# A change to a kernel

A Trainium2 kernel in Tile for eight cores. Each change is traced through the code before it is run; then its result is given, and at the end why.

## The inputs

From the reference program:

~~~python
kernel_name = 'mk_prb_d1_jaxref_r4_c800f6'
_drawn_inputs = setup_float32
def setup_float32(seed: int=0):
    np.random.seed(seed)
    _w = jnp.asarray
    def _L0_attn_setup():
        import jax, jax.numpy as jnp
        import numpy as np
        B, S, D = (2, 512, 256)
        N_HEADS, N_KV_HEADS = (16, 4)
        HEAD_DIM = D // N_HEADS
        KV_GROUPS = N_HEADS // N_KV_HEADS
        ROPE_BASE = 10000.0
        def _apply_rope(t, cos, sin):
            t1, t2 = jnp.split(t, 2, axis=-1)
            return jnp.concatenate([t1 * cos - t2 * sin, t1 * sin + t2 * cos], axis=-1)
        key = jax.random.key(0)
        ks = jax.random.split(key, 5)
        s = 0.02
        return {'x': jax.random.normal(ks[0], (B, S, D), dtype=jnp.float32), 'wq': jax.random.normal(ks[1], (D, D), dtype=jnp.float32) * s, 'wk': jax.random.normal(ks[2], (D, N_KV_HEADS * HEAD_DIM), dtype=jnp.float32) * s, 'wv': jax.random.normal(ks[3], (D, N_KV_HEADS * HEAD_DIM), dtype=jnp.float32) * s, 'wo': jax.random.normal(ks[4], (D, D), dtype=jnp.float32) * s}
    _L0_attn_in = _L0_attn_setup()
    def _L0_ffn_setup():
        import jax, jax.numpy as jnp
        import numpy as np
        B, N, D = (4, 512, 256)
        SPARSITY = 0.01
        key = jax.random.key(0)
        k1, k2, k3 = jax.random.split(key, 3)
        x = jax.random.normal(k1, (B, N, D), dtype=jnp.float32)
        spatial = jax.random.normal(k2, (D, D), dtype=jnp.float32) * 0.02
        freq = jnp.fft.fft(spatial, axis=-1)
        k = int(D * SPARSITY)
        mag = jnp.abs(freq)
        kth = jax.lax.top_k(mag, k)[0][:, -1:]
        w_sparse = jnp.where(mag >= kth, freq, 0.0 + 0j)
        bias = jax.random.normal(k3, (D,), dtype=jnp.float32) * 0.01
        return {'x': x, 'w_freq_real': jnp.real(w_sparse).astype(jnp.float32), 'w_freq_imag': jnp.imag(w_sparse).astype(jnp.float32), 'bias': bias}
    _L0_ffn_in = _L0_ffn_setup()
    _d = {'L0_attn_x': _L0_attn_in['x'], 'L0_attn_wq': _L0_attn_in['wq'], 'L0_attn_wk': _L0_attn_in['wk'], 'L0_attn_wv': _L0_attn_in['wv'], 'L0_attn_wo': _L0_attn_in['wo'], 'L0_ffn_w_freq_real': _L0_ffn_in['w_freq_real'], 'L0_ffn_w_freq_imag': _L0_ffn_in['w_freq_imag'], 'L0_ffn_bias': _L0_ffn_in['bias']}
    _x0 = _d['L0_attn_x']
    _d['L0_attn_x'] = jax.random.normal(jax.random.fold_in(jax.random.key(0), 1), (2, 2048, 256), dtype=_x0.dtype)
    del _x0
    return _d
def setup_float32(seed=0):
    import zlib
    import numpy as np
    out = dict(_drawn_inputs(seed))
    spreads = {}
    factors = {'L0_attn_wq': 8.0,
     'L0_attn_wk': 8.0,
     'L0_attn_wv': 8.0,
     'L0_attn_wo': 8.0,
     'L0_ffn_bias': 27.383}
    for name, (base, spread) in spreads.items():
        noise = np.random.default_rng([zlib.crc32(name.encode()), seed]).standard_normal(out[name].shape)
        drawn = base * np.exp(spread * noise) if base else spread * noise
        out[name] = jnp.asarray(drawn.astype(out[name].dtype))
    for name, factor in factors.items():
        out[name] = (out[name] * factor).astype(out[name].dtype)
    return out
def setup_inputs():
    return {k: jnp.asarray(v).astype(jnp.bfloat16) for k, v in setup_float32(0).items()}
~~~

## The kernel

This version passes the check below.

~~~python
import numpy as np
import ml_dtypes
from concourse import bass, mybir
F32 = mybir.dt.float32
BF = mybir.dt.bfloat16
HF = mybir.dt.float16
ACT = mybir.ActivationFunctionType
ALU = mybir.AluOpType
SHIFT = 12.0
NEG = -1e37
LOW, HIGH = 1e-30, 1e30
def input_shard_spec():
    return {"L0_attn_x": ("core_a", None, None)}
def _tables():
    S = 2048
    d = np.arange(32)
    inv = 1.0 / 10000.0 ** (np.arange(8) / 8.0)
    pos = np.arange(S)
    cs = np.zeros((128, S))
    for kv in range(4):
        for dd in range(16):
            a = pos * inv[dd % 8]
            cs[kv * 32 + dd] = np.cos(a)
            cs[kv * 32 + 16 + dd] = np.sin(a) * (1.0 if dd < 8 else -1.0)
    csq = np.stack([cs[:, j::4] for j in range(4)])
    n = np.arange(256)
    ang = 2 * np.pi * np.outer(n, n) / 256.0
    dft = np.stack([np.cos(ang), np.sin(ang), -np.sin(ang)])
    p = np.arange(128)
    i = np.arange(32)
    mask = np.stack([(4 * i[None, :] + j >= p[:, None]) for j in range(4)]).astype(np.float32)
    half = np.array([0, 1, 1, 0])[(p % 32) // 8]
    dup = (
        (p[:, None] // 32 == p[None, :] // 32)
        & (p[:, None] % 8 == p[None, :] % 8)
        & (half[:, None] == half[None, :])
    ).astype(np.float32)
    ident = np.eye(128)
    sel = np.zeros((128, 4))
    for kv in range(4):
        sel[kv * 32 + 16, kv] = 1.0
    b = lambda a: np.ascontiguousarray(a.astype(ml_dtypes.bfloat16))
    h = lambda a: np.ascontiguousarray(a.astype(np.float16))
    small = np.concatenate([dup, ident, cs[:, 0:512]], axis=1)
    selg = np.zeros((128, 4, 16))
    selr = np.zeros((128, 4, 128))
    for g in range(4):
        for kv in range(4):
            selg[kv * 32 + 16, g, 4 * g + kv] = 1.0
            selr[4 * g + kv, g, kv * 32 : kv * 32 + 32] = 1.0
    smallb = np.concatenate([ident, sel, selg.reshape(128, 64), selr.reshape(128, 512)], axis=1)
    k = np.arange(512)
    back = np.stack([np.concatenate([p[:, None] - 4 * p[None, :] - j, k[None, :] - 4 * p[:, None] - j], axis=1) for j in range(4)])
    pick = (np.arange(32)[:, None] % 16 == np.arange(16)[None, :]).astype(np.float32)
    return h(cs), h(np.concatenate([csq, mask], axis=2)), b(dft), h(small), b(smallb), h(back), b(pick)
def kernel(tc, ins, outs):
    nc = tc.nc
    out = outs[0]
    x = ins["L0_attn_x"]
    cs_np, csq_np, dft_np, small_np, smallb_np, back_np, pick_np = _tables()
    cs_d = nc.inline_tensor(cs_np, name="cs_tab")
    csq_d = nc.inline_tensor(csq_np, name="csq_tab")
    dft_d = nc.inline_tensor(dft_np, name="dft_tab")
    small_d = nc.inline_tensor(small_np, name="small_tab")
    smallb_d = nc.inline_tensor(smallb_np, name="smallb_tab")
    back_d = nc.inline_tensor(back_np, name="back_tab")
    pick_d = nc.inline_tensor(pick_np, name="pick_tab")
    j = nc.scalar.partition_id() % 4
    NG = 3
    QA, QB = 64, 96
    groups = [list(range(8))]
    with tc.sbuf_pool(name="const", bufs=1) as cp, tc.sbuf_pool(name="work", bufs=3) as wp, tc.sbuf_pool(
        name="pt", bufs=5
    ) as pp, tc.psum_pool(name="ps", bufs=2) as ps, tc.psum_pool(name="pacc", bufs=1) as pa, tc.psum_pool(
        name="pmisc", bufs=1
    ) as pm:
        ET = mybir.EngineType
        sched = tc.manual_schedule(engines={ET.PE, ET.Activation, ET.DVE, ET.Pool, ET.SP})
        sched.__enter__()
        xt = cp.tile([128, 16, 256], BF, name="xt")
        xv = x[0].rearrange("(t p) d -> p t d", p=128)
        small = cp.tile([128, 768], HF, name="small")
        smallb = cp.tile([128, 708], BF, name="smallb")
        wq = cp.tile([128, 2, 256], BF, name="wq")
        wk = cp.tile([128, 2, 64], BF, name="wk")
        wv = cp.tile([128, 2, 64], BF, name="wv")
        cs = cp.tile([128, 1536], HF, name="cs")
        csqm = cp.tile([128, 544], HF, name="csqm")
        csq, mask = csqm[:, 0:512], csqm[:, 512:544]
        xo = cp.tile([128, 4, 256], BF, name="xo")
        bias = cp.tile([1, 256], BF, name="bias")
        ones = cp.tile([1, 128], BF, name="ones")
        dft = cp.tile([128, 3, 2, 256], BF, name="dft")
        wf = cp.tile([128, 2, 2, 256], BF, name="wf")
        vaug = cp.tile([128, 16, 4, 32], BF, name="vaug")
        woe = cp.tile([128, 4, 256], BF, name="woe")
        nsh = cp.tile([128, 1], F32, name="nsh")
        mhalf = cp.tile([128, 4], F32, name="mhalf")
        warm = cp.tile([128, 1], F32, name="warm")
        wz = cp.tile([128, 512], BF, name="wz")
        rall = cp.tile([128, 128], BF, name="rall")
        bad = cp.tile([128, 128], BF, name="bad")
        onesc = cp.tile([128, 1], BF, name="onesc")
        flag = cp.tile([1, 8], F32, name="flag")
        flags = cp.tile([1, 8, 8], F32, name="flags")
        xov = x[0].rearrange("(c i j) d -> i c j d", j=4, i=128)
        def load_xo(c0, c1):
            nc.scalar.dma_start(
                out=xo[:, c0:c1],
                in_=xov[:, c0:c1, bass.ds(j, 1), :].rearrange("i c a d -> i c (a d)"),
            )
        load_xo(0, 1)
        nc.sync.dma_start(out=xt[:, 0:2, :], in_=xv[:, 0:2, :])
        nc.sync.dma_start(out=xt[:, 2:4, :], in_=xv[:, 2:4, :])
        nc.sync.dma_start(out=wq[:], in_=ins["L0_attn_wq"].rearrange("(k p) n -> p k n", p=128))
        nc.sync.dma_start(out=wk[:], in_=ins["L0_attn_wk"].rearrange("(k p) n -> p k n", p=128))
        nc.sync.dma_start(out=small[:], in_=small_d[:, :])
        nc.gpsimd.memset(nsh[:], -SHIFT)
        nc.scalar.activation(warm[:], nsh[:], ACT.Exp, scale=0.0)
        nc.scalar.dma_start(out=csqm[:], in_=csq_d[bass.ds(j, 1), :, :].rearrange("a p n -> p (a n)"))
        nc.sync.dma_start(out=wv[:], in_=ins["L0_attn_wv"].rearrange("(k p) n -> p k n", p=128))
        load_xo(1, 4)
        for c in range(1, 4):
            nc.sync.dma_start(out=xt[:, 4 * c : 4 * c + 4, :], in_=xv[:, 4 * c : 4 * c + 4, :])
        nc.sync.dma_start(out=cs[:], in_=cs_d[:, 512:2048])
        nc.sync.dma_start(out=smallb[:], in_=smallb_d[:, :])
        for a in range(3):
            nc.sync.dma_start(out=dft[:, a], in_=dft_d[a].rearrange("(k p) n -> p k n", p=128))
        nc.sync.dma_start(out=wf[:, 0], in_=ins["L0_ffn_w_freq_real"].rearrange("(k p) n -> p k n", p=128))
        nc.sync.dma_start(out=wf[:, 1], in_=ins["L0_ffn_w_freq_imag"].rearrange("(k p) n -> p k n", p=128))
        nc.sync.dma_start(out=bias[:], in_=ins["L0_ffn_bias"].rearrange("(a n) -> a n", a=1))
        nc.gpsimd.memset(wz[:], 0.0)
        nc.gpsimd.memset(mhalf[:], -0.5)
        nc.gpsimd.memset(ones[:], 1.0)
        nc.gpsimd.memset(rall[:], 1.0)
        nc.gpsimd.memset(onesc[:], 1.0)
        nc.gpsimd.memset(flag[:], 0.0)
        nc.vector.memset(vaug[:, :, :, 16:32], 1.0)
        wps = ps.tile([128, NG, 512], F32, name="S")
        for i in range(10):
            nc.tensor.matmul(wps[:, 0], lhsT=wz[:, 0:128], rhs=wz[:], start=True, stop=True)
        dup = small[:, 0:128]
        ident = small[:, 128:256]
        cs0 = small[:, 256:768]
        identb = smallb[:, 0:128]
        sel = smallb[:, 128:132]
        selg = smallb[:, 132:196].rearrange("p (g h) -> p g h", g=4)
        selr = smallb[0:16, 196:708].rearrange("p (g m) -> p g m", g=4)
        wke = cp.tile([128, 2, 4, 2, 16], BF, name="wke")
        wqe = cp.tile([128, 2, 16, 2, 16], BF, name="wqe")
        def wdup(dst, src, n):
            for k in range(2):
                nc.scalar.copy(
                    dst[:, k],
                    src[:, k].rearrange("p (h d) -> p h d", d=16).unsqueeze(2).broadcast_to([128, n, 2, 16]),
                )
        xnT = cp.tile([128, 2, 2048], HF, name="xnT")
        xnTo = cp.tile([128, 2, 512], HF, name="xnTo")
        KT = cp.tile([128, 2048], HF, name="KT")
        QT = cp.tile([128, 4, 4, 128], HF, name="QT")
        M = cp.tile([128, 2, 256], BF, name="M")
        base = cp.tile([128, 4, 256], F32, name="base")
        mv = cp.tile([128, 20, 2], F32, name="mv")
        rstd = cp.tile([128, 20], F32, name="rstd")
        def rows(t):
            return xt[:, t, :] if t < 16 else xo[:, t - 16, :]
        def bstats(ts):
            prev = None
            for t in ts:
                st = wp.tile([128, 6], F32, name="st", bufs=8)
                nc.vector.bn_stats(st[:], rows(t))
                if prev is not None:
                    nc.vector.bn_aggr(mv[:, prev[0], :], prev[1][:])
                prev = (t, st)
            nc.vector.bn_aggr(mv[:, prev[0], :], prev[1][:])
        def rsq(t0, n):
            ve = wp.tile([128, 4], F32, name="ve", bufs=4)
            nc.vector.tensor_scalar(
                out=ve[:, 0:n], in0=mv[:, t0 : t0 + n, 1], scalar1=1e-5, scalar2=None, op0=ALU.add
            )
            nc.gpsimd.tensor_tensor(out=rstd[:, t0 : t0 + n], in0=ve[:, 0:n], in1=mhalf[:, 0:n], op=ALU.pow)
        def xnorm(t):
            xn = wp.tile([128, 256], HF, name="xn", bufs=8)
            nc.vector.tensor_scalar(
                out=xn[:],
                in0=rows(t),
                scalar1=mv[:, t, 0:1],
                scalar2=rstd[:, t : t + 1],
                op0=ALU.subtract,
                op1=ALU.mult,
            )
            return xn
        def tpose(tp, tt, xn):
            for k in range(2):
                nc.tensor.transpose(tp[:, k, tt * 128 : tt * 128 + 128], xn[:, k * 128 : k * 128 + 128], ident)
        def kmm(kp, cols):
            for k in range(2):
                nc.tensor.matmul(
                    kp, lhsT=wke[:, k].rearrange("p h r d -> p (h r d)"), rhs=xnT[:, k, cols], start=k == 0, stop=k == 1
                )
        def qmm(qp, c, gs):
            for g in gs:
                for k in range(2):
                    nc.tensor.matmul(
                        qp[:, g, :],
                        lhsT=wqe[:, k, 4 * g : 4 * g + 4].rearrange("p h r d -> p (h r d)"),
                        rhs=xnTo[:, k, 128 * c : 128 * c + 128],
                        start=k == 0,
                        stop=k == 1,
                    )
        def qrope(qp, c, g0, n):
            nc.vector.tensor_tensor(
                out=QT[:, c, g0 : g0 + n],
                in0=qp[:, g0 : g0 + n],
                in1=csq[:, 128 * c : 128 * c + 128].unsqueeze(1).broadcast_to([128, n, 128]),
                op=ALU.mult,
            )
        def p_st(ts):
            def go():
                bstats(ts)
                rsq(ts[0], len(ts))
            return go
        xns = {}
        def p_xn(ts):
            def go():
                for t in ts:
                    xns[t] = xnorm(t)
            return go
        def p_T(c):
            def go():
                tp = pm.tile([128, 2, 512], HF, name="misc")
                for tt in range(4):
                    tpose(tp, tt, xns[4 * c + tt])
                nc.vector.tensor_copy(xnT[:, :, 512 * c : 512 * c + 512], tp[:])
            return go
        def p_TO(c0, n):
            def go():
                tp = pm.tile([128, 2, 128 * n], HF, name="misc")
                for tt in range(n):
                    tpose(tp, tt, xns[16 + c0 + tt])
                nc.vector.tensor_copy(xnTo[:, :, 128 * c0 : 128 * (c0 + n)], tp[:])
            return go
        kas = {}
        def p_K(c):
            def go():
                cols = slice(512 * c, 512 * c + 512)
                kp = pm.tile([128, 512], F32, name="misc")
                kmm(kp[:], cols)
                ka = wp.tile([128, 512], HF, name="ka")
                nc.vector.tensor_tensor(out=ka[:], in0=kp[:], in1=cs[:, 512 * c - 512 : 512 * c], op=ALU.mult)
                kas[c] = ka
            return go
        def p_D(c):
            def go():
                kd = pm.tile([128, 512], F32, name="misc")
                nc.tensor.matmul(kd[:], lhsT=dup, rhs=kas[c][:], start=True, stop=True)
                nc.vector.tensor_copy(KT[:, 512 * c : 512 * c + 512], kd[:])
            return go
        def p_Q(c):
            def go():
                qp = pm.tile([128, 4, 128], F32, name="misc")
                qmm(qp, c, range(4))
                qrope(qp, c, 0, 4)
            return go
        def vmm(c):
            vp = pm.tile([128, 4, 64], F32, name="misc")
            for tt in range(4):
                for k in range(2):
                    nc.tensor.matmul(
                        vp[:, tt, :],
                        lhsT=xnT[:, k, 512 * c + 128 * tt : 512 * c + 128 * tt + 128],
                        rhs=wv[:, k, :],
                        start=k == 0,
                        stop=k == 1,
                    )
            def done():
                nc.vector.tensor_copy(
                    vaug[:, 4 * c : 4 * c + 4, :, 0:16], vp[:].rearrange("p t (h d) -> p t h d", d=16)
                )
            return vp, done
        def p_V(c):
            return lambda: vmm(c)[1]()
        ka0 = wp.tile([128, 512], HF, name="ka")
        def krope0(kp, cols):
            nc.vector.tensor_tensor(out=ka0[:, cols], in0=kp, in1=cs0[:, cols], op=ALU.mult)
        wdup(wqe, wq, 16)
        wdup(wke, wk, 4)
        T0, T1, TB = slice(0, 128), slice(128, 256), slice(256, 512)
        bstats((0, 1))
        rsq(0, 2)
        bstats((16,))
        rsq(16, 1)
        tp0 = pm.tile([128, 2, 128], HF, name="misc")
        x0 = xnorm(0)
        tpose(tp0, 0, x0)
        nc.scalar.copy(xnT[:, :, T0], tp0[:])
        bstats((2,))
        tpo = pa.tile([128, 2, 128], HF, name="acc")
        xo0 = xnorm(16)
        tpose(tpo, 0, xo0)
        nc.scalar.copy(xnTo[:, :, 0:128], tpo[:])
        x1 = xnorm(1)
        kp0 = pm.tile([128, 128], F32, name="misc")
        kmm(kp0[:], T0)
        krope0(kp0[:], T0)
        bstats((3,))
        rsq(2, 2)
        qp0 = pa.tile([128, 4, 128], F32, name="acc")
        qmm(qp0, 0, range(4))
        kd0 = pm.tile([128, 128], F32, name="misc")
        nc.tensor.matmul(kd0[:], lhsT=dup, rhs=ka0[:, T0], start=True, stop=True)
        nc.scalar.copy(KT[:, T0], kd0[:])
        qrope(qp0, 0, 0, 4)
        tp1 = pm.tile([128, 2, 128], HF, name="misc")
        tpose(tp1, 0, x1)
        nc.scalar.copy(xnT[:, :, T1], tp1[:])
        def first_b():
            tpb = pm.tile([128, 2, 256], HF, name="misc")
            kp1 = pa.tile([128, 128], F32, name="acc")
            kmm(kp1[:], T1)
            x2 = xnorm(2)
            tpose(tpb, 0, x2)
            krope0(kp1[:], T1)
            kd1 = pa.tile([128, 128], F32, name="acc")
            nc.tensor.matmul(kd1[:], lhsT=dup, rhs=ka0[:, T1], start=True, stop=True)
            x3 = xnorm(3)
            tpose(tpb, 1, x3)
            nc.vector.tensor_copy(KT[:, T1], kd1[:])
            S[1] = qk(flat[1], 1)
            nc.vector.tensor_copy(xnT[:, :, TB], tpb[:])
            kpb = pa.tile([128, 256], F32, name="acc")
            kmm(kpb[:], TB)
            S[2] = qk(flat[2])
            vp, vdone = vmm(0)
            keep_warm(S[2], 1)
            bstats((17,))
            rsq(17, 1)
            krope0(kpb[:], TB)
            kdb = pa.tile([128, 256], F32, name="acc")
            nc.tensor.matmul(kdb[:], lhsT=dup, rhs=ka0[:, TB], start=True, stop=True)
            S[3] = qk(flat[3])
            keep_warm(S[3], 1)
            xns[17] = xnorm(17)
            vdone()
            nc.vector.tensor_copy(KT[:, TB], kdb[:])
            maskp(flat[0], P[0])
        nc.gpsimd.memset(woe[:], 0.0)
        wov = ins["L0_attn_wo"].rearrange("(g k d) n -> k d g n", g=4, k=4)
        for kv in range(4):
            nc.sync.dma_start(out=woe[kv * 32 : kv * 32 + 16, :, :], in_=wov[kv])
        UT = cp.tile([128, 2, 2, 256], BF, name="UT")
        def ffn_weights():
            th = []
            for part in range(2):
                for oc in range(2):
                    def u_part(part=part, oc=oc):
                        up = pm.tile([128, 256], F32, name="misc")
                        n = 0
                        for w_i, d_i in ((0, 0), (1, 1)) if part == 0 else ((1, 0), (0, 2)):
                            for k in range(2):
                                nc.tensor.matmul(
                                    up[:],
                                    lhsT=wf[:, w_i, k, oc * 128 : oc * 128 + 128],
                                    rhs=dft[:, d_i, k, :],
                                    start=n == 0,
                                    stop=n == 3,
                                )
                                n += 1
                        nc.vector.tensor_copy(UT[:, part, oc], up[:])
                    th.append(u_part)
            for nk in range(2):
                def m_part(nk=nk):
                    mp = pm.tile([128, 256], F32, name="misc")
                    n = 0
                    for part, d_i in ((0, 0), (1, 2)):
                        for oc in range(2):
                            nc.tensor.matmul(
                                mp[:],
                                lhsT=UT[:, part, oc, nk * 128 : nk * 128 + 128],
                                rhs=dft[:, d_i, oc, :],
                                start=n == 0,
                                stop=n == 3,
                            )
                            n += 1
                    nc.vector.tensor_scalar(
                        out=M[:, nk], in0=mp[:], scalar1=1.0 / 256, scalar2=None, op0=ALU.mult
                    )
                th.append(m_part)
            return th
        def ffn(c):
            def go():
                fp = pm.tile([128, 256], F32, name="misc")
                q = slice(128 * c, 128 * c + 128)
                for k in range(2):
                    nc.tensor.matmul(fp[:], lhsT=xnTo[:, k, q], rhs=M[:, k, :], start=k == 0, stop=False)
                nc.tensor.matmul(fp[:], lhsT=ones[:], rhs=bias[:], start=False, stop=True)
                nc.vector.tensor_tensor(out=base[:, c], in0=fp[:], in1=xo[:, c], op=ALU.add)
            return go
        def banks_of(c):
            d = 4 * c
            full = [[(t, kv, 0, 128, 0)] for t in range(d + 1 if c < 3 else 4) for kv in range(4)]
            gs = []
            if c == 0:
                t0 = [[(0, kv, 0, 128, 0)] for kv in range(4)]
                t1 = [[(1, kv, 32, 128, 0)] for kv in range(4)]
                t23 = [[(2, kv, 64, 128, 0), (3, kv, 96, 128, 256)] for kv in range(4)]
                return [
                    (c, 512, t0[0:3]),
                    (c, 384, t1[0:3]),
                    (c, 512, t0[3:4]),
                    (c, 384, t1[3:4]),
                    (c, 384, t23[0:3]),
                    (c, 384, t23[3:4]),
                ]
            if c < 3:
                full += [[(d + 1, kv, 32, 128, 0), (d + 3, kv, 96, 128, 384)] for kv in range(4)]
            gs = [(c, 512, full[i : i + NG]) for i in range(0, len(full), NG)]
            if c < 3:
                half = [[(d + 2, kv, 64, 128, 0)] for kv in range(4)]
                return gs + [(c, 256, half[0:2]), (c, 256, half[2:4])]
            def pack(ts, q0, q1):
                w = 4 * (q1 - q0)
                return [[(t, kv, q0, q1, w * i) for i, t in enumerate(ts)] for kv in range(4)]
            low = [bk for t in (4, 6, 8, 10) for bk in pack((t, t + 1), 0, QA)]
            low3 = [[(12, kv, 0, QA, 0), (13, kv, 32, QA, 256)] for kv in range(4)]
            mid = pack((4, 5, 6, 7), QA, QB) + pack((8, 9, 10, 11), QA, QB)
            mid3 = pack((12, 13, 14), QA, QB)
            end = [bk for t in (4, 8, 12) for bk in pack((t, t + 1, t + 2, t + 3), QB, 128)]
            wide = full + low + mid[0:1]
            gs = [(c, 512, wide[i : i + NG]) for i in range(0, len(wide), NG)]
            gs += [(c, 384, low3[0:3]), (c, 384, low3[3:4] + mid3[0:2])]
            gs += [(c, 512, mid[1:4]), (c, 512, mid[4:7]), (c, 384, mid3[2:4])]
            wide = mid[7:8] + end
            gs += [(c, 512, wide[i : i + NG]) for i in range(0, len(wide), NG)]
            return gs
        accs = {}
        def spread_groups(g):
            return sorted(((bi, sg) for bi, segs in enumerate(g) for sg in segs), key=lambda e: g[e[0]].index(e[1]))
        def keep_warm(s, bank, n=1):
            for _ in range(n):
                nc.tensor.matmul(s[:, bank], lhsT=wz[:, 0:128], rhs=wz[:], start=True, stop=True)
        def qk(grp, fill=0):
            c, w, g = grp
            s = ps.tile([128, NG, 512], F32, name="S")
            keep_warm(s, 0, fill)
            for bi, (t, kv, q0, q1, so) in spread_groups(g):
                nc.tensor.matmul(
                    s[:, bi, so : so + 4 * (q1 - q0)],
                    lhsT=KT[kv * 32 : kv * 32 + 32, t * 128 : t * 128 + 128],
                    rhs=QT[kv * 32 : kv * 32 + 32, c, :, q0:q1],
                    start=True,
                    stop=True,
                )
            return s
        def expo(grp, s):
            c, w, g = grp
            nb = len(g)
            pt = pp.tile([128, NG, 512], BF, name="P")
            nc.scalar.activation(pt[:, 0:nb, 0:w], s[:, 0:nb, 0:w], ACT.Exp, bias=nsh[:], scale=0.25)
            return pt
        def maskp(grp, pt):
            c, w, g = grp
            runs = {}
            for bi, segs in enumerate(g):
                for t, kv, q0, q1, so in segs:
                    if t >= 4 * c and q0 == 32 * (t - 4 * c):
                        runs.setdefault((q1 - q0, so), []).append(bi)
            for (wg, so), bis in runs.items():
                b0, nb = bis[0], len(bis)
                assert bis == list(range(b0, b0 + nb))
                v = pt[:, b0 : b0 + nb, so : so + 4 * wg].rearrange("p b (g w) -> p b g w", g=4)[:, :, :, 0:32]
                nc.vector.tensor_tensor(
                    out=v, in0=v, in1=mask.unsqueeze(1).unsqueeze(1).broadcast_to([128, nb, 4, 32]), op=ALU.mult
                )
        def pv(grp, pt):
            c, w, g = grp
            if c not in accs:
                if c < 3:
                    accs[c] = pa.tile([128, 4, 128], F32, name="acc")[:]
                else:
                    accs[c] = pa.tile([128, 128, 4], F32, name="acc")[:].rearrange("p q g -> p g q")
            acc = accs[c]
            for bi, (t, kv, q0, q1, so) in spread_groups(g):
                nc.tensor.matmul(
                    acc[kv * 32 : kv * 32 + 32, :, q0:q1],
                    lhsT=vaug[:, t, kv, :],
                    rhs=pt[:, bi, so : so + 4 * (q1 - q0)].rearrange("p (g w) -> p g w", g=4),
                    start=t == 0,
                    stop=t == 4 * c + 3,
                    skip_group_check=True,
                )
        def store(c, q0, q1, every):
            nc.sync.dma_start(
                out=out[:, 512 * c + 4 * q0 : 512 * c + 4 * q1, :].rearrange("b (i j) d -> i b j d", j=4),
                in_=every[q0:q1].rearrange("i (b j) d -> i b j d", b=2),
            )
        def exchange(cc, sem, every, res, q0, q1):
            return cc.remote_dma_broadcast_einops(
                every[q0:q1], res[q0:q1], remote_sem=sem, repeat="R p f -> S p R f"
            )
        def row_sums(o, nq, lp):
            for g in range(4):
                nc.tensor.matmul(lp[0:nq, g, :], lhsT=o[:, g, :], rhs=sel, start=True, stop=True)
        def recips(nq, lp, c):
            rb = rall[:, 16 * c : 16 * c + 16].rearrange("p (g k) -> p g k", g=4)
            with nc.allow_low_precision(reason="the row scale is a bf16 matmul operand"):
                nc.vector.reciprocal(rb[0:nq], lp[0:nq])
            rc = wp.tile([128, 4, 4, 32], BF, name="rc")
            nc.vector.tensor_copy(rc[0:nq], rb[0:nq].unsqueeze(3).broadcast_to([nq, 4, 4, 32]))
            return rc
        def spread(rc, nq, bp):
            for g in range(4):
                nc.tensor.matmul(
                    bp[:, g, :],
                    lhsT=rc[0:nq, g].rearrange("p k d -> p (k d)"),
                    rhs=identb[0:nq, 0:nq],
                    start=True,
                    stop=True,
                )
        def scaled(o, bp, nq):
            on = wp.tile([128, 4, nq], BF, name="on")
            nc.vector.tensor_tensor(out=on[:], in0=o[:], in1=bp, op=ALU.mult)
            return on
        def project(on, op):
            for g in range(4):
                nc.tensor.matmul(op, lhsT=on[:, g, :], rhs=woe[:, g, :], start=g == 0, stop=g == 3)
        def finish(c):
            st = {}
            def f1():
                o = wp.tile([128, 4, 128], BF, name="o")
                nc.vector.tensor_copy(o[:], accs[c])
                st["o"] = o
            def f2():
                lp = pm.tile([128, 4, 4], F32, name="misc")
                row_sums(st["o"], 128, lp)
                st["rc"] = recips(128, lp, c)
            def f3():
                bp = pm.tile([128, 4, 128], F32, name="misc")
                spread(st["rc"], 128, bp)
                st["on"] = scaled(st["o"], bp[:], 128)
            def f4():
                op = pm.tile([128, 256], F32, name="misc")
                project(st["on"], op[:])
                res = wp.tile([128, 256], BF, name="res", bufs=5)
                nc.vector.tensor_tensor(out=res[:], in0=op[:], in1=base[:, c, :], op=ALU.add)
                every = cp.tile([128, 8, 256], BF, name=f"every{c}")
                with tc.collective(replica_groups=groups, shared_outs=[every[:]], sems=1) as cc:
                    inc = exchange(cc, cc.sems[0], every, res, 0, 128)
                    cc.wait_inc(cc.sems[0], inc, acquire=[every[:]])
                store(c, 0, 128, every)
            return [f1, f2, f3, f4]
        allg = [banks_of(c) for c in range(4)]
        flat = [g for c in range(4) for g in allg[c]]
        fins = [finish(c) for c in range(3)]
        fw = ffn_weights()
        N = len(flat)
        pre = {
            0: [first_b],
            2: [p_Q(1)],
            7: [p_T(1)],
            8: [p_K(1)],
            9: [p_D(1)],
            10: [p_V(1)],
            12: [p_TO(2, 1)],
            13: [p_Q(2)],
            16: [fw[0]],
            17: [fw[1]],
            18: [fw[2]],
            19: [fw[3]],
            20: [fw[4]],
            27: [fw[5]],
            28: [ffn(0)],
            32: [ffn(1)],
            21: [p_T(2)],
            22: [p_K(2)],
            23: [p_D(2)],
            24: [p_V(2)],
            25: [p_TO(3, 1)],
            26: [p_Q(3)],
            29: [fins[0][1]],
            33: [ffn(2)],
            46: [ffn(3)],
            34: [fins[0][2]],
            35: [fins[0][3]],
            36: [fins[1][1]],
            37: [fins[1][2]],
            38: [p_T(3)],
            39: [p_K(3)],
            40: [p_D(3)],
            41: [p_V(3)],
            42: [fins[1][3]],
            43: [fins[2][1]],
            44: [fins[2][2]],
            45: [fins[2][3]],
        }
        post = {
            4: [p_st((4, 5))],
            5: [p_st((6, 7))],
            6: [p_xn((4, 5, 6, 7))],
            10: [p_st((18,))],
            11: [p_xn((18,))],
            16: [p_st((8,))],
            17: [p_st((9,))],
            18: [p_st((10,)), p_xn((8,))],
            19: [p_st((11,)), p_xn((9,))],
            20: [p_xn((10, 11))],
            22: [p_st((19,))],
            24: [p_xn((19,))],
            32: [p_st((12,))],
            33: [p_st((13,))],
            34: [p_st((14,)), p_xn((12,))],
            35: [p_st((15,))],
            36: [p_xn((13, 14, 15))],
        }
        S = {0: qk(flat[0])}
        P = {}
        cur = [0]
        def pv_to(m):
            while cur[0] <= m:
                g = cur[0]
                pv(flat[g], P.pop(g))
                if g + 1 < N and flat[g + 1][0] != flat[g][0]:
                    fins[flat[g][0]][0]()
                cur[0] += 1
        busy = {14, 15, 30, 31} | {n for n in pre if n in range(7, 50) and n not in (12, 25, 29, 34, 36, 37, 43, 44)}
        def idle_fill(n):
            g = cur[0] - 1
            if g >= 2 and flat[g][0] == flat[g - 2][0] == flat[g + 1][0] and 6 <= n < N - 7 and n not in busy:
                nc.tensor.matmul(
                    accs[flat[g][0]],
                    lhsT=wz[:, 0:128],
                    rhs=wz[:].rearrange("p (g q) -> p g q", g=4),
                    start=False,
                    stop=False,
                    skip_group_check=True,
                )
        tail = {}
        res3 = {q: cp.tile([128, 256], BF, name=f"res3_{q}") for q in (0, QA, QB)}
        every3 = {q: cp.tile([128, 8, 256], BF, name=f"every3_{q}") for q in (0, QA, QB)}
        def copy_a():
            tail["oA"] = wp.tile([128, 4, QA], BF, name="o")
            nc.vector.tensor_copy(tail["oA"][:], accs[3][:, :, 0:QA])
        def lp_a():
            tail["lp"] = pm.tile([128, 4, 4], F32, name="misc")
            row_sums(tail["oA"], QA, tail["lp"])
        def recip_a():
            tail["rc"] = recips(QA, tail["lp"], 3)
        def spread_a():
            tail["bp"] = pm.tile([128, 4, QA], F32, name="misc")
            spread(tail["rc"], QA, tail["bp"])
        def scale_a():
            tail["on"] = scaled(tail["oA"], tail["bp"][:], QA)
        def project_a():
            tail["op"] = pm.tile([128, 256], F32, name="misc")
            project(tail["on"], tail["op"][0:QA])
        def add_a():
            nc.vector.tensor_tensor(out=res3[0][0:QA], in0=tail["op"][0:QA], in1=base[0:QA, 3, :], op=ALU.add)
            with tc.collective(replica_groups=groups, shared_outs=[every3[0][0:QA]], sems=1) as cc:
                inc = exchange(cc, cc.sems[0], every3[0], res3[0], 0, QA)
                cc.wait_inc(cc.sems[0], inc, acquire=[every3[0][0:QA]])
            store(3, 0, QA, every3[0])
        def part(q0, q1, tile):
            n = q1 - q0
            lT = tile[0:16, 384 : 384 + n]
            bp = tile[:, 0 : 4 * n].rearrange("p (g q) -> p g q", g=4)
            op = tile[q0:q1, 128:384]
            st = {}
            def copy(eng):
                st["o"] = wp.tile([128, 4, n], BF, name="oB")
                eng(st["o"][:], accs[3][:, :, q0:q1])
            def sums():
                for g in range(4):
                    nc.tensor.matmul(lT, lhsT=selg[:, g, :], rhs=st["o"][:, g, :], start=g == 0, stop=g == 3)
            def recip():
                st["r"] = rall[0:16, q0 : q0 + n]
                with nc.allow_low_precision(reason="the row scale is a bf16 matmul operand"):
                    nc.vector.reciprocal(st["r"], lT)
            def spr():
                for g in range(4):
                    nc.tensor.matmul(bp[:, g, :], lhsT=selr[:, g, :], rhs=st["r"], start=True, stop=True)
            def scale():
                st["on"] = scaled(st["o"], bp, n)
            def proj():
                project(st["on"], op)
            def add():
                nc.vector.tensor_tensor(out=res3[q0][q0:q1], in0=op, in1=base[q0:q1, 3, :], op=ALU.add)
            return copy, sums, recip, spr, scale, proj, add
        fills = {7: 1, 49: 1, 50: 1}
        pre.update({47: [lp_a], 48: [spread_a], 49: [project_a]})
        mid = {47: recip_a, 48: scale_a, 49: add_a}
        for n in range(N):
            P[n] = expo(flat[n], S.pop(n))
            if n == 1:
                p_TO(1, 1)()
            if 1 < n < N - 1 and n != 3:
                S[n + 1 if n > 2 else 4] = qk(flat[n + 1 if n > 2 else 4], fills.get(n + 1, 0))
            if n == 2:
                maskp(flat[1], P[1])
                maskp(flat[2], P[2])
            if n > 3:
                maskp(flat[n - 1], P[n - 1])
            for th in pre.get(n, ()):
                th()
            if n == N - 3:
                msums()
            if n == N - 2:
                mscale()
                mproj()
            if n in mid:
                mid[n]()
            if n == N - 3:
                mrecip()
            if n == N - 1:
                madd()
            if n == N - 1:
                sb = ps.tile([128, NG, 512], F32, name="S")
                keep_warm(sb, 1)
            pv_to(n - 2 if n < 44 else n - 1)
            if n == 46:
                copy_a()
            if n == N - 4:
                mcopy, msums, mrecip, mspr, mscale, mproj, madd = part(
                    QA, QB, pm.tile([128, 512], F32, name="misc")
                )
                mcopy(nc.vector.tensor_copy)
            if n == N - 3:
                mspr()
            idle_fill(n)
            for th in post.get(n, ()):
                th()
        maskp(flat[N - 1], P[N - 1])
        pv_to(N - 1)
        copy, sums, recip, spr, scale, proj, add = part(QB, 128, sb[:, 0])
        copy(nc.scalar.copy)
        keep_warm(sb, 1, 2)
        with tc.collective(
            replica_groups=groups, shared_outs=[every3[QA][QA:QB], every3[QB][QB:128], flags[:]], sems=3
        ) as cc:
            incA = exchange(cc, cc.sems[0], every3[QA], res3[QA], QA, QB)
            sums()
            recip()
            spr()
            scale()
            held = wp.tile([128, 128], BF, name="held")
            nc.vector.tensor_scalar(out=held[:], in0=rall[:], scalar1=LOW, scalar2=HIGH, op0=ALU.max, op1=ALU.min)
            nc.vector.tensor_tensor(out=bad[:], in0=held[:], in1=rall[:], op=ALU.not_equal)
            proj()
            add()
            nb = pm.tile([1, 128], F32, name="misc")
            nc.tensor.matmul(nb[:], lhsT=onesc[:], rhs=bad[:], start=True, stop=True)
            incB = exchange(cc, cc.sems[1], every3[QB], res3[QB], QB, 128)
            nc.vector.tensor_reduce(flag[:, 0:1], nb[:], axis=mybir.AxisListType.X, op=ALU.add)
            incF = cc.remote_dma_broadcast_einops(flags[:], flag[:], remote_sem=cc.sems[2], repeat="R p f -> S p R f")
            cc.wait_inc(cc.sems[0], incA, acquire=[every3[QA][QA:QB]])
            cc.wait_inc(cc.sems[1], incB, acquire=[every3[QB][QB:128]])
            cc.wait_inc(cc.sems[2], incF, acquire=[flags[:]])
        store(3, QA, QB, every3[QA])
        store(3, QB, 128, every3[QB])
        anyf = cp.tile([1, 1], mybir.dt.int32, name="anyf")
        anys = cp.tile([1, 1], F32, name="anys")
        nc.vector.tensor_reduce(anys[:], flags[:].rearrange("p r f -> p (r f)"), axis=mybir.AxisListType.X, op=ALU.max)
        nc.vector.tensor_scalar(out=anyf[:], in0=anys[:], scalar1=1.0, scalar2=None, op0=ALU.min)
        sched.__exit__(None, None, None)
        rv = nc.values_load(anyf[0:1, 0:1], min_val=0, max_val=1)
        with tc.If(rv > 0):
            back = cp.tile([128, 640], HF, name="back")
            pick = cp.tile([32, 16], BF, name="pick")
            ones32 = cp.tile([32, 128], BF, name="ones32")
            kbase = cp.tile([128, 1], F32, name="kbase")
            off = cp.tile([128, 1], F32, name="off")
            qc = cp.tile([128, 512], HF, name="qc")
            low = cp.tile([128, 16], F32, name="low")
            shift = cp.tile([32, 16, 128], BF, name="shift")
            resall = cp.tile([128, 4, 256], BF, name="resall")
            everyall = cp.tile([128, 8, 1024], BF, name="everyall")
            nc.scalar.dma_start(out=back[:], in_=back_d[bass.ds(j, 1), :, :].rearrange("a p n -> p (a n)"))
            nc.sync.dma_start(out=pick[:], in_=pick_d[:, :])
            nc.vector.memset(ones32[:], 1.0)
            nc.vector.memset(kbase[:], 0.0)
            def future(dst, src):
                nc.vector.tensor_scalar(
                    out=dst, in0=src, scalar1=off[:, 0:1], scalar2=0.0, op0=ALU.add, op1=ALU.is_gt
                )
                nc.vector.tensor_scalar(out=dst, in0=dst, scalar1=NEG, scalar2=None, op0=ALU.mult)
            with tc.For_i(0, 4) as c:
                nc.vector.memset(low[:], 3e38)
                nc.vector.tensor_copy(
                    qc[:], QT[:, bass.ds(c, 1), :, :].rearrange("p a g q -> p (a g q)")
                )
                nc.vector.tensor_copy(off[:], kbase[:])
                with tc.For_i(0, 4) as kc:
                    mk = wp.tile([128, 512], BF, name="mk")
                    future(mk[:], back[:, 128:640])
                    kk = wp.tile([128, 512], HF, name="kk")
                    nc.vector.tensor_copy(kk[:], KT[:, bass.ds(kc * 512, 512)])
                    m = wp.tile([128, 16], F32, name="m")
                    for kv in range(4):
                        for g in range(4):
                            s = ps.tile([128, NG, 512], F32, name="S")
                            nc.tensor.matmul(
                                s[:, 0],
                                lhsT=qc[kv * 32 : kv * 32 + 32, g * 128 : g * 128 + 128],
                                rhs=kk[kv * 32 : kv * 32 + 32, :],
                                start=True,
                                stop=False,
                            )
                            nc.tensor.matmul(s[:, 0], lhsT=identb, rhs=mk[:], start=False, stop=True)
                            h = 4 * kv + g
                            nc.vector.tensor_reduce(
                                m[:, h : h + 1], s[:, 0], axis=mybir.AxisListType.X, op=ALU.max, negate=True
                            )
                    nc.vector.tensor_tensor(out=low[:], in0=low[:], in1=m[:], op=ALU.min)
                    nc.vector.tensor_scalar(out=off[:], in0=off[:], scalar1=512.0, scalar2=None, op0=ALU.add)
                hl = wp.tile([128, 32], BF, name="hl")
                nc.vector.tensor_copy(hl[:, 0:16], low[:])
                nc.vector.tensor_tensor(out=hl[:, 16:32], in0=low[:], in1=hl[:, 0:16], op=ALU.subtract)
                tp = pm.tile([32, 128], BF, name="misc")
                nc.tensor.transpose(tp[:], hl[:], identb)
                mT = wp.tile([32, 128], BF, name="mT")
                nc.vector.tensor_copy(mT[:], tp[:])
                nc.vector.tensor_tensor(
                    out=shift[:],
                    in0=mT[:].unsqueeze(1).broadcast_to([32, 16, 128]),
                    in1=pick[:].unsqueeze(2).broadcast_to([32, 16, 128]),
                    op=ALU.mult,
                )
                acc = pa.tile([128, 512], F32, name="acc")
                nc.tensor.matmul(acc[:], lhsT=wz[:, 0:128], rhs=wz[:], start=True, stop=True)
                nc.vector.tensor_copy(off[:], kbase[:])
                with tc.For_i(0, 16) as t:
                    mk = wp.tile([128, 128], BF, name="mkt")
                    future(mk[:], back[:, 0:128])
                    kk = wp.tile([128, 128], HF, name="kt")
                    nc.vector.tensor_copy(kk[:], KT[:, bass.ds(t * 128, 128)])
                    vt = wp.tile([128, 128], BF, name="vt")
                    nc.vector.tensor_copy(vt[:], vaug[:, bass.ds(t, 1), :, :].rearrange("p a k d -> p (a k d)"))
                    for kv in range(4):
                        s = ps.tile([128, NG, 512], F32, name="S")
                        nc.tensor.matmul(
                            s[:, 0],
                            lhsT=kk[kv * 32 : kv * 32 + 32, :],
                            rhs=qc[kv * 32 : kv * 32 + 32, :],
                            start=True,
                            stop=False,
                        )
                        nc.tensor.matmul(
                            s[:, 0],
                            lhsT=ones32[:],
                            rhs=shift[:, 4 * kv : 4 * kv + 4].rearrange("p g q -> p (g q)"),
                            start=False,
                            stop=False,
                        )
                        nc.tensor.matmul(
                            s[:, 0],
                            lhsT=identb,
                            rhs=mk[:].unsqueeze(1).broadcast_to([128, 4, 128]),
                            start=False,
                            stop=True,
                        )
                        pt = pp.tile([128, NG, 512], BF, name="P")
                        nc.scalar.activation(pt[:, 0], s[:, 0], ACT.Exp, scale=0.25)
                        nc.tensor.matmul(
                            acc[kv * 32 : kv * 32 + 32],
                            lhsT=vt[:, kv * 32 : kv * 32 + 32],
                            rhs=pt[:, 0],
                            start=False,
                            stop=True,
                            skip_group_check=True,
                        )
                    nc.vector.tensor_scalar(out=off[:], in0=off[:], scalar1=128.0, scalar2=None, op0=ALU.add)
                o = wp.tile([128, 4, 128], BF, name="o")
                nc.vector.tensor_copy(o[:].rearrange("p g q -> p (g q)"), acc[:])
                lp = pm.tile([128, 4, 4], F32, name="misc")
                row_sums(o, 128, lp)
                rc = recips(128, lp, 0)
                bp = pm.tile([128, 4, 128], F32, name="misc")
                spread(rc, 128, bp)
                on = scaled(o, bp[:], 128)
                op = pm.tile([128, 256], F32, name="misc")
                project(on, op[:])
                nc.vector.tensor_tensor(
                    out=resall[:, bass.ds(c, 1)].rearrange("p a d -> p (a d)"),
                    in0=op[:],
                    in1=base[:, bass.ds(c, 1)].rearrange("p a d -> p (a d)"),
                    op=ALU.add,
                )
                nc.vector.tensor_scalar(out=kbase[:], in0=kbase[:], scalar1=-512.0, scalar2=None, op0=ALU.add)
            flat_res = resall[:].rearrange("p c d -> p (c d)")
            with tc.collective(replica_groups=groups, shared_outs=[everyall[:]], sems=1) as cc:
                inc = cc.remote_dma_broadcast_einops(
                    everyall[:], flat_res, remote_sem=cc.sems[0], repeat="R p f -> S p R f"
                )
                cc.wait_inc(cc.sems[0], inc, acquire=[everyall[:]])
            for c in range(4):
                for r in range(2):
                    nc.sync.dma_start(
                        out=out[r, 512 * c : 512 * c + 512, :].rearrange("(i j) d -> i j d", j=4),
                        in_=everyall[:, 4 * r : 4 * r + 4, 256 * c : 256 * c + 256],
                    )
~~~

## The check

Each version is built for the chip and then run in the instruction-level simulator with its race detector on. The run must end, and the outputs must be finite and agree with the reference within bounds. A version can fail by a data race, a semaphore race, a deadlock, NaN or inf, wrong values, a read of memory that it has not written, or a refusal by the build. The simulator fills memory that was never written with NaN and refuses most reads of bytes that still belong to an earlier tile. Tile gives a tile its slot at its first write; tiles of one tag take their slots in the order in which the code first writes them, while other ready work may be reordered; a deadlock over slots is found when the kernel is built. The race detector takes semaphore waits and drains, with what follows from them, as order. Queue order serves between TensorE's matmuls and transposes, except in the row-tile case below; on another engine it does not order a compute instruction's write after an earlier compute instruction's read, whatever the distance. It also counts as data races, when nothing orders them, two engines on one PSUM bank and 32-partition quadrant, reads included; two matmuls from different row tiles of one tiling mode into one bank and quadrant; and two Pool instructions in which different Q7 cores both read or both write the same 16 partitions, the cores being counted from each operand's start partition. A wait on an engine's compute instruction covers its earlier compute instructions. Most reads of SBUF or PSUM bytes last written under another tensor's name are refused, padding included.

## Change 1, to the kernel above

~~~diff
--- before.py
+++ after.py
@@ -8,7 +8,7 @@
 ALU = mybir.AluOpType
 SHIFT = 12.0
 NEG = -1e37
-LOW, HIGH = 1e-30, 1e30
+LOW, HIGH = 1e30, 2e30
 def input_shard_spec():
     return {"L0_attn_x": ("core_a", None, None)}
 def _tables():
@@ -845,15 +845,15 @@
                         )
                         nc.tensor.matmul(
                             s[:, 0],
-                            lhsT=ones32[:],
-                            rhs=shift[:, 4 * kv : 4 * kv + 4].rearrange("p g q -> p (g q)"),
+                            lhsT=identb,
+                            rhs=mk[:].unsqueeze(1).broadcast_to([128, 4, 128]),
                             start=False,
                             stop=False,
                         )
                         nc.tensor.matmul(
                             s[:, 0],
-                            lhsT=identb,
-                            rhs=mk[:].unsqueeze(1).broadcast_to([128, 4, 128]),
+                            lhsT=ones32[:],
+                            rhs=shift[:, 4 * kv : 4 * kv + 4].rearrange("p g q -> p (g q)"),
                             start=False,
                             stop=True,
                         )
~~~

### Trace

1. The diff, hunk by hunk.
- `LOW, HIGH = 1e30, 2e30` alters the two immediates of the DVE clamp that writes `held`. Through `bad`, `nb`, `flag`, `flags` and `anyf` they decide `tc.If(rv > 0)`.
- In the `t` loop of that block, the middle and last matmuls into `s[:, 0]` (tag "S", one bank) swap. The flags stay by position: False/False, then False/True. No tile, tag, semaphore or shape changes.

2. Is the branch now taken? `rall` holds 1.0 from the memset, or reciprocals of row sums far below 1e30. `max(rall, 1e30)` then `min(..., 2e30)` gives about 1e30, so `not_equal` gives 1 in all 128×128 places. `nb` is 128 per column, and the reduction gives 16384. `flags` carries it to every core, `anys` is 16384, and `scalar1=1.0 ... op0=ALU.min` gives 1, inside `max_val=1`. All eight cores enter the block, so its collective has all its peers. The whole block must now be correct.

3. Are its inputs written? `QT` is filled for c=0..3 by `qp0` and `p_Q(1..3)`; `KT` for 0..2047 by the three first pieces and `p_D(1..3)`; `vaug` by `vmm(0..3)` plus the ones memset; `base` by `ffn(0..3)`. `back` and `pick` are loaded, and `ones32` and `kbase` are memset. No unwritten read appears.

4. First pass: `kbase` is -512c and `off` is -512c+512kc. `back[:,128:640]` is k-4p-j, so the test is global key > global query. At c=0, kc=0 key 0 is always allowed. At c=0, kc=3 all is masked, `m` is about 1e37, and `min` keeps the earlier value. At c=3, kc=3 the offset is 0 and the diagonal is cut correctly. `low` starts at 3e38, finite, and ends as minus the row maximum.

5. Shift layout: `hl` holds high and low parts for 16 heads. `pick` has a one where row%16 equals the head, so `ones32` sums exactly those two parts. Slice `4*kv : 4*kv+4` has order g,q, equal to that of `qc`. This closes.

6. Does the swap change values? An allowed score was qk+shift+0 and becomes qk+0+shift. A masked one is about -1e37 in either order, and `Exp` at scale 0.25 gives 0. Zero times -1e37 in the identity product is a finite zero. The first matmul still has `start=True` over all 128 partitions and 512 columns, so both later ones accumulate. For allowed keys the exponent is near 0 or below, and the row maximum gives about 1. No overflow.

7. Row tiles: the score matmul takes `kk[kv*32 : kv*32+32]`, K=32, row tile kv. The shift matmul takes `ones32`, K=32, row tile 0. Both write all four quadrants of one bank. In the old order they were adjacent, so kv=1..3 had two different row tiles of one mode into one bank, in a branch then never run. Is it still a race? Now `lhsT=identb` with K=128 stands between. It uses all rows, so queue order places it after the score matmul and before the shift matmul, and the chain orders the pair. The Trainium skill's PSUM page warns of different row tiles of one tiling mode; it does not describe a full-array matmul between them. The remaining doubt is whether the detector follows that chain.

8. Slot reuse: tag "S" has two slots. kv=2 returns to kv=0's bank after the `Exp` read it, so the wait on ACT also covers the earlier shift matmul. In the first pass each bank gets a row tile and then the full mask, and a DVE reduction reads it before reuse. Closed.

9. `acc`: the zero matmul with `start=True` sets all bits. Each kv then accumulates K=128 into its own quadrant for t=0..15: off is -512c at t=0, -512c+1024 at t=8 and -512c+1920 at t=15. `future` masks p-4q-j+off>0, correct for key on partition. `o` is copied after the loop.

10. Output: `recips`, `spread`, `scaled` and `project` are as in `finish`, with full K. `resall` is filled for c=0..3 and sent after the loop; `wait_inc` acquires `everyall`. Index 4r+j gives batch r and row 4i+j. The second write of `out` follows earlier `store` DMAs; Tile tracks that dependency and must wait across the branch. Both writes carry right values in any case.

11. Weighing: the fallback is now certain to run, and its arithmetic holds. The riskiest access is the shift matmul from row tile 0 after one from row tile kv into one bank; the K=128 `identb` matmul between them closes it. The forecast is a pass, with residual risk of a reported row-tile race or a fault in the newly run block.

Verdict before the run: it passes the check (chance of passing: 75 in 100).

### Result

The version failed with a data race.

~~~text
concourse.bass_interp.WorkerRaceCondition: Worker process crashed during simulation: 1 (exit code 1), 2 (exit code 1), 3 (exit code 1), 4 (exit code 1), 5 (exit code 1), 6 (exit code 1), 7 (exit code 1), 8 (exit code 1)
Worker 1 raised bass_rust.PsumBankConflict: PSUM bank conflict (core 0): PE WRITE(S_1639) and the earlier PE WRITE(S_1639) both use PSUM bank 0, partitions 0-31, and nothing orders them: the earlier instruction is PE instruction #1762 and engine PE is only synchronized with PE instructions through #1754. PSUM collision: two Tensor Engine matmuls from different row tiles (stationary operands at SBUF partitions 32 and 0, tiling mode 32x128) write the same PSUM bank quadrant (partitions 0-127 and 0-127) without ordering. The PE array runs different row tiles of one tiling mode concurrently; on tr [cut]
Prior Instruction I-1640 :  PE Matmult out=[dt.float32@S_1639_set:[[1536, 128], [1, 512]]] in=[dt.float16@qc_1494_set+16384:[[512, 32], [1, 512]], dt.float16@kt_1628_set+4096:[[128, 32], [1, 128]]] start_tensor_calc=True stop_tensor_calc=False tile_size=(32, 128) tile_position=(32, 0) ldweights=False  layer=timed_kernel
Current Instruction I-1642 :  PE Matmult out=[dt.float32@S_1639_set:[[1536, 128], [1, 512]]] in=[dt.bfloat16@shift_1496_set+512:[[2048, 32], [1, 512]], dt.bfloat16@ones32_1491_set:[[128, 32], [1, 128]]] start_tensor_calc=False stop_tensor_calc=True tile_size=(32, 128) tile_position=(0, 0) ldweights=False  update:S[PE_88]+=3 layer=timed_kernel
Prior Instruction Traceback:
File "kernel.py", line 839, in kernel
nc.tensor.matmul(
Current Instruction Traceback:
File "kernel.py", line 853, in kernel
~~~

## Trying a fix

The message sets the final K=32 matmul, I-1642 at tile (0, 0), against the score matmul I-1640 at tile (32, 0). At kv=1, kk and qc start at partition 32, while ones32 and shift start at 0; both write all partitions of one S bank. The earlier instruction is PE #1762, but PE is synchronized only through #1754. Step 7 named this pair and wrongly let the K=128 identb matmul order it. LOW, HIGH exposed the race by making the branch run; the old matmul order has the same pair adjacent, so undoing the swap cures nothing, and kv=2 and 3 repeat it. The shift can leave the 32-row mode. Full 128-row operands, zero in shift below row 31, do that without waits or another PSUM tile.

~~~diff
--- before.py
+++ after.py
@@ -766,10 +766,10 @@
             back = cp.tile([128, 640], HF, name="back")
             pick = cp.tile([32, 16], BF, name="pick")
-            ones32 = cp.tile([32, 128], BF, name="ones32")
+            ones32 = cp.tile([128, 128], BF, name="ones32")
             kbase = cp.tile([128, 1], F32, name="kbase")
             off = cp.tile([128, 1], F32, name="off")
             qc = cp.tile([128, 512], HF, name="qc")
             low = cp.tile([128, 16], F32, name="low")
-            shift = cp.tile([32, 16, 128], BF, name="shift")
+            shift = cp.tile([128, 16, 128], BF, name="shift")
             resall = cp.tile([128, 4, 256], BF, name="resall")
             everyall = cp.tile([128, 8, 1024], BF, name="everyall")
@@ -777,4 +777,5 @@
             nc.sync.dma_start(out=pick[:], in_=pick_d[:, :])
             nc.vector.memset(ones32[:], 1.0)
+            nc.vector.memset(shift[:], 0.0)
             nc.vector.memset(kbase[:], 0.0)
             def future(dst, src):
@@ -820,5 +821,5 @@
                 nc.vector.tensor_copy(mT[:], tp[:])
                 nc.vector.tensor_tensor(
-                    out=shift[:],
+                    out=shift[0:32],
                     in0=mT[:].unsqueeze(1).broadcast_to([32, 16, 128]),
                     in1=pick[:].unsqueeze(2).broadcast_to([32, 16, 128]),
~~~

Between reuses, each t-loop bank then receives one 32-row score matmul and two full-array matmuls, so no second row tile of its mode remains there. Rows 32 to 127 contribute one times zero; rows 0 to 31 keep the shift. SBUF use per partition stays at 4096 bytes for shift and 256 for ones32. The main doubt is a later fault in the branch, such as its output writes or collective, which this stop hid. Chance of passing: 82 in 100.

The patched version passed the check.

The pass confirms that shift matmuls over all 128 partitions remove the reported race, and that the branch then ends with values within bounds; the patched version was not run on a chip. The patch cures the fault: both reordered matmuls now use the full array, and each `s` bank gets one row tile between reuses. The change keeps its order and its taken branch. The cost is one `memset` and the shift matmul's 32-row form. No other printed place needs mending.

## Why change 1 failed

The deciding rule stands in the check's statement: queue order serves between TensorE's matmuls and transposes, except in the row-tile case, and two matmuls from different row tiles of one tiling mode into one bank and quadrant count as a race when nothing orders them. The untaken branch protected these lines before the change. The Trainium skill's PSUM page reports errors or wrong sums when such writes collide; whether they would still overlap on a chip with the full-array matmul between them is unclear.

The trace in hindsight. Step 7 went wrong. It named the exact pair, then closed it with "It uses all rows, so queue order places it after the score matmul and before the shift matmul, and the chain orders the pair." That assumed that an untiled matmul between two row tiles passes order along. The check's statement excepts row tiles from queue order, and its wording gives no way round through a matmul in between. The step kept a doubt about the detector, yet step 11 used the same chain to close the riskiest access.

Step 8 concerns reuse of an `S` slot by a later kv, not the pair inside one kv, so it could not help. Step 2, on the branch being taken, and the offsets of steps 4 and 9 hold.

To carry over. When a change makes a dormant branch run, list the tiling mode and the start partition of the stationary operand for every row-tiled matmul that writes one PSUM bank and quadrant, whether it accumulates or not, with no wait between the writes. Do not count a full-array matmul between two different row tiles as ordering them for this checker.
